# A change to a kernel

A Trainium2 kernel in Tile for eight cores. Each change is traced through the code before it is run; then its result is given, and at the end why.

## The inputs

From the reference program:

~~~python
kernel_name = 'mk_vit_tower_d1_tok_img1024_r4_9f3988'
~~~

The reference program's inputs, by name, type and shape, before any split over the cores:

~~~text
x: bfloat16 [4, 512, 256, 4]
L0_tok_weight: bfloat16 [256, 4]
L0_tok_weighted_sum: bfloat16 [256, 256]
L0_attn_W_qkv: bfloat16 [256, 768]
L0_attn_b_qkv: bfloat16 [768]
L0_attn_W_proj: bfloat16 [256, 256]
L0_attn_b_proj: bfloat16 [256]
L0_ffn_Wr: bfloat16 [256, 8]
L0_ffn_br: bfloat16 [8]
L0_ffn_W1: bfloat16 [8, 256, 1024]
L0_ffn_b1: bfloat16 [8, 1024]
L0_ffn_W2: bfloat16 [8, 1024, 256]
L0_ffn_b2: bfloat16 [8, 256]
~~~

## The kernel

This version passes the check below.

~~~python
import contextlib
import numpy as np
import ml_dtypes
from concourse import mybir
import concourse.bass as bass
from concourse.kernels.custom_comms import mesh
from concourse.libnrt import PhysicalAddress, get_dma_mask_from_physical, logical_to_physical_core_id
F = mybir.dt.float32
B = mybir.dt.bfloat16
I32 = mybir.dt.int32
AF = mybir.ActivationFunctionType
OP = mybir.AluOpType
AX = mybir.AxisListType
GROUPS = [list(range(8))]
BF = ml_dtypes.bfloat16
def input_shard_spec():
    return {"x": (("core_a", "core_b"), None, None, None)}
def _slopes():
    s = np.array([2.0 ** (-0.5 * (i + 1)) for i in range(16)], np.float32)
    return s.astype(BF).astype(np.float32)
def _constants():
    sl = _slopes()
    iloc = np.arange(256, dtype=np.float32)
    qc = np.zeros((2, 128, 4, 256), np.float32)
    kc = np.zeros((128, 4, 512), np.float32)
    for h in range(16):
        t, r = h // 4, 32 * (h % 4)
        for par in range(2):
            qc[par, r + 16, t, 128:] = sl[h]
            qc[par, r + 17, t, 128:] = -iloc[128:]
            qc[par, r + 18, t, :] = par * sl[h]
            qc[par, r + 19, t, :] = -iloc * par
        kc[r + 16, t, 0:128] = iloc[:128]
        kc[r + 17, t, 0:128] = sl[h]
        kc[r + 18, t, 256:] = iloc - 256
        kc[r + 19, t, 256:] = sl[h]
    p = np.arange(128)
    tri = np.minimum(p[None, :] - p[:, None], 0).astype(np.float32)
    slopes = np.array([2.0 ** (-0.5 * (i + 1)) for i in range(16)])
    decay = np.exp(slopes[None, :, None] * np.minimum(p[:, None, None] - p[None, None, :], 0)).astype(np.float32)
    eye = np.eye(128, dtype=np.float32)
    upper = (p[:, None] < p[None, :]).astype(np.float32)
    iota1 = np.broadcast_to(np.arange(1, 257, dtype=np.float32), (128, 256))
    misc = np.concatenate([eye, tri, upper, iota1], axis=1)
    pmask = np.zeros((8, 128, 8), np.float32)
    for r in range(8):
        pmask[r, :, :r] = 1.0
    return qc, kc, decay, misc, pmask
def kernel(tc, ins, outs):
    nc = tc.nc
    qc_np, kc_np, se_np, misc_np, pmask_np = _constants()
    qc_d = nc.inline_tensor(qc_np.astype(BF), name="c_qc")
    kc_d = nc.inline_tensor(kc_np.astype(BF), name="c_kc")
    se_d = nc.inline_tensor(se_np.astype(BF), name="c_se")
    misc_d = nc.inline_tensor(misc_np.astype(BF), name="c_misc")
    pmask_d = nc.inline_tensor(pmask_np, name="c_pmask")
    xin = ins["x"][:, :, :, :].rearrange("b t i d -> (b t) (i d)")
    with (
        tc.tile_pool(name="sb", bufs=1) as sb,
        tc.tile_pool(name="wk", bufs=2) as wk,
        nc.allow_non_contiguous_dma(reason="small bias vectors"),
        contextlib.ExitStack() as phase,
    ):
        pbig = phase.enter_context(tc.tile_pool(name="pbig", bufs=2, space=bass.MemoryType.PSUM))
        psm = phase.enter_context(tc.tile_pool(name="psm", bufs=2, space=bass.MemoryType.PSUM))
        pacc = phase.enter_context(tc.tile_pool(name="pacc", bufs=2, space=bass.MemoryType.PSUM))
        def big(shape, dt=F):
            return pbig.tile(shape, dt, name="big", tag="big")
        def sm(shape, dt=F):
            return psm.tile(shape, dt, name="sm", tag="sm")
        def acc(shape, dt=F):
            return pacc.tile(shape, dt, name="acc", tag="acc")
        ET = mybir.EngineType
        pid = nc.sync.partition_id()
        half = pid % 2
        identt = sb.tile([128, 128], B, name="identt")
        wsb = sb.tile([128, 2, 256], B, name="wsb")
        wsm = sb.tile([128, 2, 4], B, name="wsm")
        xs = [sb.tile([128, 2, 1024], B, name=f"x{hf}") for hf in range(2)]
        wqkv = sb.tile([128, 2, 768], B, name="wqkv")
        qc = sb.tile([128, 4, 256], B, name="qc")
        kc = sb.tile([128, 4, 512], B, name="kc")
        decay = sb.tile([128, 16, 128], B, name="decay")
        misc = sb.tile([128, 640], B, name="misc")
        bv = sb.tile([128, 2], B, name="bv")
        wproj = sb.tile([128, 2, 256], B, name="wproj")
        bproj = sb.tile([1, 256], B, name="bproj")
        bpc = sb.tile([128, 2], B, name="bpc")
        br = sb.tile([128, 8], B, name="br")
        wr = sb.tile([128, 2, 8], B, name="wr")
        pmask = sb.tile([128, 8], F, name="pmask")
        b1p = sb.tile([128, 1024], B, name="b1p")
        b1T = sb.tile([128, 8, 8], F, name="b1T")
        b2p = sb.tile([8, 256], B, name="b2p")
        w1 = [sb.tile([128, 2, 1024], B, name=f"w1_{e}") for e in range(8)]
        w2 = [sb.tile([128, 8, 256], B, name=f"w2_{e}") for e in range(8)]
        bqkv = ins["L0_attn_b_qkv"]
        junk = sb.tile([128, 512], B, name="junk")
        brow = sb.tile([1, 2, 16, 32], B, name="brow")
        quarter = sb.tile([1, 2], B, name="quarter")
        nc.vector.memset(junk[:], 0.0)
        nc.vector.memset(brow[:], 0.0)
        nc.vector.memset(quarter[:, 0:1], 0.25)
        nc.vector.memset(quarter[:, 1:2], 1.0)
        oT = sb.tile([128, 2, 768], B, name="oT")
        SW = sb.tile([128, 2, 768], B, name="SW")
        nc.vector.memset(b1p[:], 0.0)
        nc.vector.memset(SW[:], 0.0)
        every = [sb.tile([128, 8, 256], B, name=f"every{t}") for t in range(2)]
        wqk = sb.tile([128, 2, 2, 16, 32], B, name="wqk")
        nc.gpsimd.memset(wqk[:], 0.0)
        with tc.manual_schedule(engines={ET.SP}):
            nc.scalar.dma_start(out=identt[:], in_=misc_d[:, 0:128])
            nc.scalar.dma_start(out=wsb[:], in_=ins["L0_tok_weighted_sum"][:, :].rearrange("(b p) i -> p b i", p=128))
            nc.scalar.dma_start(out=wsm[:], in_=ins["L0_tok_weight"][:, :].rearrange("(b p) d -> p b d", p=128))
            for t in range(2):
                nc.sync.dma_start(out=xs[0][:, t, :], in_=xin[bass.ds(half * 256 + t * 128, 128), :])
            nc.sync.dma_start(out=xs[1][:], in_=xin[bass.ds((1 - half) * 256, 256), :].rearrange("(t p) f -> p t f", p=128))
            nc.scalar.dma_start(out=wqkv[:], in_=ins["L0_attn_W_qkv"][:, :].rearrange("(b p) f -> p b f", p=128))
            nc.sync.dma_start(out=qc[:], in_=qc_d[bass.ds(half, 1), :, :, :].rearrange("o p t q -> p (o t) q"))
            nc.scalar.dma_start(out=brow[:, :, :, 0:16], in_=bqkv[0:512].rearrange("(o w h d) -> o w h d", o=1, w=2, d=16))
            nc.sync.dma_start(out=kc[:], in_=kc_d[:, :, :])
            nc.sync.dma_start(out=bv[:], in_=bqkv[512:768].rearrange("(b p) -> p b", p=128))
            nc.sync.dma_start(out=decay[:], in_=se_d[:, :, :])
            nc.sync.dma_start(out=misc[:, 128:640], in_=misc_d[:, 128:640])
            nc.sync.dma_start(out=wproj[:], in_=ins["L0_attn_W_proj"][:, :].rearrange("(b p) f -> p b f", p=128))
            nc.sync.dma_start(out=bproj[:], in_=ins["L0_attn_b_proj"][:].rearrange("(o c) -> o c", o=1))
            nc.sync.dma_start(out=bpc[:], in_=ins["L0_attn_b_proj"][:].rearrange("(b p) -> p b", p=128))
            nc.sync.dma_start(out=br[:], in_=ins["L0_ffn_br"][:].partition_broadcast(128))
            nc.sync.dma_start(out=wr[:], in_=ins["L0_ffn_Wr"][:, :].rearrange("(b p) e -> p b e", p=128))
            nc.sync.dma_start(out=pmask[:], in_=pmask_d[bass.ds(pid, 1), :, :].rearrange("o p r -> (o p) r"))
            nc.sync.dma_start(out=b1p[0:8, :], in_=ins["L0_ffn_b1"][:, :])
            nc.sync.dma_start(out=b2p[:], in_=ins["L0_ffn_b2"][:, :])
            for e in range(8):
                nc.sync.dma_start(out=w1[e][:], in_=ins["L0_ffn_W1"][e, :, :].rearrange("(k p) h -> p k h", p=128))
                nc.sync.dma_start(out=w2[e][:], in_=ins["L0_ffn_W2"][e, :, :].rearrange("(k p) h -> p k h", p=128))
        ident = identt[:]
        upper = misc[:, 256:384]
        iota1 = misc[:, 384:640]
        dg = sb.tile([128, 2, 4, 128], B, name="dg")
        wsmf = sb.tile([128, 2, 4], F, name="wsmf")
        wt_hi = sb.tile([128, 2, 4, 256], B, name="wt_hi")
        va = sb.tile([128, 4, 16, 17], B, name="va")
        mhalf = sb.tile([128, 2], F, name="mhalf")
        bqkf = sb.tile([128, 2, 4], F, name="bqkf")
        hnT = sb.tile([128, 2, 512], B, name="hnT")
        hres = sb.tile([128, 2, 256], F, name="hres")
        qa = sb.tile([128, 4, 256], B, name="qa")
        ka = sb.tile([128, 4, 512], B, name="ka")
        wflat = wqk[:].rearrange("p c w h d -> p c w (h d)")
        wbb = sb.tile([128, 2, 128], B, name="wbb")
        ones = sb.tile([128, 128], B, name="ones")
        avg = sb.tile([128, 128], B, name="avg")
        wrc = sb.tile([128, 2, 8], F, name="wrc")
        wrs = sb.tile([128, 2, 2, 8], B, name="wrs")
        wpT = sb.tile([128, 2, 256], B, name="wpT")
        wpr = sb.tile([128, 2, 8], F, name="wpr")
        wprs = sb.tile([128, 2, 2, 8], B, name="wprs")
        wts_ = sb.tile([128, 2, 2, 4, 8], B, name="wts_")
        wtr = sb.tile([128, 2, 4, 8], F, name="wtr")
        wtrs = sb.tile([128, 2, 2, 4, 8], B, name="wtrs")
        lres = sb.tile([128, 2, 8], F, name="lres")
        def token_weights(ib, ob, ps):
            nc.tensor.matmul(ps, wsb[:, ob, ib * 128:(ib + 1) * 128], dg[:, ob], start=True, stop=True)
            return wt_hi[:, ib, :, ob * 128:(ob + 1) * 128]
        xT = {}
        def turn_x(hf, t, copy):
            xp = (sm if hf == 0 else acc)([128, 8, 128], B)
            for ib in range(2):
                for d in range(4):
                    src = xs[hf][:, t, :].rearrange("p (b i d) -> p b i d", b=2, d=4)[:, ib, :, d]
                    nc.tensor.transpose(xp[:, ib * 4 + d, :], src, ident)
            xT[hf, t] = sb.tile([128, 8, 128], B, name=f"xT{hf}{t}")
            copy(xT[hf, t][:], xp[:])
        hps, hns, pads = {}, {}, {}
        stat = {}
        def tokens(hf, t, pool, c0=0, c1=8):
            if c0 == 0:
                if hf == 1:
                    pads[t] = pool([128, 512])
                    hps[hf, t] = pads[t][:, 0:256]
                else:
                    hps[hf, t] = pool([128, 256])
            hp = hps[hf, t]
            for c in range(c0, c1):
                nc.tensor.matmul(hp[:], xT[hf, t][:, c, :], wt_hi[:, c // 4, c % 4, :], start=(c == 0), stop=(c == 7), skip_group_check=True)
        def moments(hf, t):
            hp = hps[hf, t]
            st = wk.tile([128, 6], F, name="st")
            mv = wk.tile([128, 2], F, name="mv")
            rstd = wk.tile([128, 1], F, name="rstd")
            nc.vector.bn_stats(st[:], hp[:])
            nc.vector.bn_aggr(mv[:], st[:])
            nc.vector.tensor_scalar(rstd[:], mv[:, 1:2], 1e-5, None, op0=OP.add)
            nc.gpsimd.tensor_tensor(rstd[:], rstd[:], mhalf[:, 0:1], op=OP.pow)
            stat[hf, t] = mv, rstd
        def moments1():
            st = wk.tile([128, 2, 6], F, name="st1")
            mv = wk.tile([128, 2, 2], F, name="mv1")
            rstd = wk.tile([128, 2], F, name="rstd1")
            for t in range(2):
                nc.vector.bn_stats(st[:, t, :], hps[1, t][:])
            yield
            for t in range(2):
                nc.vector.bn_aggr(mv[:, t, :], st[:, t, :])
            yield
            nc.vector.tensor_scalar(rstd[:], mv[:, :, 1], 1e-5, None, op0=OP.add)
            nc.gpsimd.tensor_tensor(rstd[:], rstd[:], mhalf[:, 0:2], op=OP.pow)
            for t in range(2):
                stat[1, t] = mv[:, t, :], rstd[:, t:t + 1]
            yield
        def normal(hf, t):
            hp, (mv, rstd) = hps[hf, t], stat[hf, t]
            hn = wk.tile([128, 256], B, name="hn")
            nc.vector.tensor_scalar(hn[:], hp[:], mv[:, 0:1], rstd[:], op0=OP.subtract, op1=OP.mult)
            hns[hf, t] = hn
        def turn_h(hf, t):
            tp = (big if hf == 0 else sm)([128, 2, 128], B)
            for cb in range(2):
                nc.tensor.transpose(tp[:, cb, :], hns[hf, t][:, cb * 128:(cb + 1) * 128], ident)
            c0 = hf * 256 + t * 128
            nc.vector.tensor_copy(hnT[:, :, c0:c0 + 128], tp[:])
        def queries(t, pool=sm):
            ps = pool([128, 256])
            for cb in range(2):
                nc.tensor.matmul(ps[:], wflat[:, cb, 0, t * 128:(t + 1) * 128], hnT[:, cb, 0:256], start=(cb == 0), stop=(cb == 1))
            nc.vector.scalar_tensor_tensor(qa[:, t, :], ps[:], bqkf[:, 0, t:t + 1], qc[:, t, :], op0=OP.add, op1=OP.add)
        def keys(hf, t, pool=sm):
            ps = pool([128, 256])
            cs = slice(hf * 256, hf * 256 + 256)
            for cb in range(2):
                nc.tensor.matmul(ps[:], wflat[:, cb, 1, t * 128:(t + 1) * 128], hnT[:, cb, cs], start=(cb == 0), stop=(cb == 1))
            nc.vector.scalar_tensor_tensor(ka[:, t, cs], ps[:], bqkf[:, 1, t:t + 1], kc[:, t, cs], op0=OP.add, op1=OP.add)
        def values(hf, copy):
            ps = sm([128, 2, 256])
            for t in range(2):
                for cb in range(2):
                    c0 = hf * 256 + t * 128
                    nc.tensor.matmul(ps[:, t, :], hnT[:, cb, c0:c0 + 128], wqkv[:, cb, 512:768], start=(cb == 0), stop=(cb == 1))
            copy(va[:, hf * 2:hf * 2 + 2, :, 0:16], ps[:].rearrange("p t (h d) -> p t h d", d=16))
        pv, pw = [], []
        pts = {}
        def router_weights():
            ps = sm([128, 8])
            for cb in range(2):
                nc.tensor.matmul(ps[:], avg[:], wr[:, cb, :], start=(cb == 0), stop=(cb == 1))
            for cb in range(2):
                nc.vector.tensor_tensor(wrc[:, cb, :], wr[:, cb, :], ps[:], op=OP.subtract)
            nc.vector.tensor_copy(wrs[:, :, 0, :], wrc[:])
            nc.vector.tensor_tensor(wrs[:, :, 1, :], wrc[:], wrs[:, :, 0, :], op=OP.subtract)
            tp = sm([128, 2, 256], B)
            for a in range(2):
                for b in range(2):
                    nc.tensor.transpose(tp[:, b, a * 128:(a + 1) * 128], wproj[:, a, b * 128:(b + 1) * 128], ident)
            nc.vector.tensor_copy(wpT[:], tp[:])
        def expert_bias():
            ps = sm([128, 8, 8])
            for hb in range(8):
                nc.tensor.matmul(ps[:, hb, :], b1p[0:8, hb * 128:(hb + 1) * 128], identt[0:8, 0:8], start=True, stop=True)
            nc.vector.tensor_copy(b1T[:], ps[:])
        def output_bias():
            ps = sm([128, 256])
            for cb in range(2):
                nc.tensor.matmul(ps[:], bv[:, cb:cb + 1].to_broadcast([128, 128]), wproj[:, cb, :], start=(cb == 0), stop=False)
            nc.tensor.matmul(ps[:], ones[0:1, :], bproj[:], start=False, stop=True)
            nc.vector.tensor_copy(obias[:], ps[:])
        def residual_fold():
            wt = wk.tile([128, 2, 4, 8], F, name="wt")
            nc.vector.tensor_tensor(wt[:], wsm[:].unsqueeze(3).to_broadcast([128, 2, 4, 8]), wrc[:].unsqueeze(2).to_broadcast([128, 2, 4, 8]), op=OP.mult)
            nc.vector.tensor_copy(wts_[:, :, 0], wt[:])
            nc.vector.tensor_tensor(wts_[:, :, 1], wt[:], wts_[:, :, 0], op=OP.subtract)
        def folds():
            p1 = big([128, 2, 8])
            p2 = sm([128, 2, 4, 8])
            for a in range(2):
                for b in range(2):
                    for i in range(2):
                        nc.tensor.matmul(p1[:, a, :], wpT[:, b, a * 128:(a + 1) * 128], wrs[:, b, i, :], start=(b == 0 and i == 0), stop=(b == 1 and i == 1))
            for ib in range(2):
                for ob in range(2):
                    for i in range(2):
                        nc.tensor.matmul(p2[:, ib], wsb[:, ob, ib * 128:(ib + 1) * 128], wts_[:, ob, i], start=(ob == 0 and i == 0), stop=(ob == 1 and i == 1))
            nc.vector.tensor_copy(wpr[:], p1[:])
            nc.vector.tensor_copy(wtr[:], p2[:])
            nc.vector.tensor_copy(wprs[:, :, 0, :], wpr[:])
            nc.vector.tensor_copy(wtrs[:, 0], wtr[:])
            nc.vector.tensor_tensor(wprs[:, :, 1, :], wpr[:], wprs[:, :, 0, :], op=OP.subtract)
            nc.vector.tensor_tensor(wtrs[:, 1], wtr[:], wtrs[:, 0], op=OP.subtract)
        rl = []
        def residual_logits(q):
            if q == 0:
                rl.append(big([128, 2, 8]))
            ps = rl[0]
            for c in range(8):
                for i in range(2):
                    nc.tensor.matmul(ps[:, q, :], xT[0, q][:, c, :], wtrs[:, i, c // 4, c % 4, :], start=(c == 0 and i == 0), stop=False)
            for i in range(2):
                for cb in range(2):
                    nc.tensor.matmul(ps[:, q, :], bv[:, cb:cb + 1].to_broadcast([128, 128]), wprs[:, cb, i, :], start=False, stop=False)
                    nc.tensor.matmul(ps[:, q, :], bpc[:, cb:cb + 1].to_broadcast([128, 128]), wrs[:, cb, i, :], start=False, stop=(i == 1 and cb == 1))
            if q == 1:
                nc.vector.tensor_copy(lres[:], ps[:])
        def stay1(n):
            for i in range(n):
                nc.tensor.matmul(pads[i % 2][:, 256:512], junk[:, 0:128], junk[:, 0:256], start=False, stop=False, skip_group_check=True)
        def stay(n):
            for i in range(n):
                nc.tensor.matmul(pw[i % 2][:, 272:512], junk[:, 0:128], junk[:, 0:240], start=False, stop=False, skip_group_check=True)
        def scores(hf, pair):
            t, g = pair // 2, (pair % 2) * 2
            pt = sb.tile([128, 2, 2, 256], B, name=f"pt{hf}{pair}", tag="pt", bufs=9)
            ps = big([128, 2, 2, 256])
            for k in range(2):
                for a in range(2):
                    r = 32 * (g + a)
                    nc.tensor.matmul(ps[:, a, k, :], ka[r:r + 32, t, (hf * 2 + k) * 128:(hf * 2 + k + 1) * 128], qa[r:r + 32, t, :], start=True, stop=True, tile_position=(r, 0))
            nc.scalar.activation(pt[:], ps[:], AF.Exp)
            pts[hf, pair] = pt
        def fade(pair):
                pt = pts[0, pair]
                dgl = pt[:].rearrange("p a k (s q) -> p a (k s) q", q=128)[:, :, 0::3, :]
                nc.gpsimd.tensor_tensor(dgl, dgl, decay[:, pair * 2:pair * 2 + 2, :].unsqueeze(2).to_broadcast([128, 2, 2, 128]), op=OP.mult)
        def weighted(hf, pair):
            pt = pts[hf, pair]
            for a in range(2):
                h = pair * 2 + a
                for q in range(2):
                    for k in range(2):
                        if len(pv) < 2:
                            pw.append(acc([128, 512]))
                            pv.append(pw[-1][:, 0:272].rearrange("p (h d) -> p h d", d=17))
                        nc.tensor.matmul(pv[q][:, h, :], pt[:, a, k, q * 128:(q + 1) * 128], va[:, hf * 2 + k, h, :], start=(hf == 0 and h == 0 and k == 0), stop=(hf == 1 and k == 1), skip_group_check=True)
        h2 = sb.tile([128, 2, 256], F, name="h2")
        xnb = sb.tile([128, 2, 256], B, name="xnb")
        st2 = sb.tile([128, 2, 6], F, name="st2")
        mv2 = sb.tile([128, 2, 2], F, name="mv2")
        rstd2 = sb.tile([128, 2], F, name="rstd2")
        lg = sb.tile([128, 2, 8], F, name="lg")
        lgc = sb.tile([128, 2, 8], F, name="lgc")
        rs = sb.tile([128, 2, 16], F, name="rs")
        y = sb.tile([128, 2, 256], B, name="y")
        yT = [sb.tile([128, 2, 128], B, name=f"yT{cb}") for cb in range(2)]
        obias = sb.tile([128, 256], F, name="obias")
        hhi = sb.tile([128, 2, 256], B, name="hhi")
        hlo = sb.tile([128, 2, 256], B, name="hlo")
        nmean = sb.tile([128, 2], F, name="nmean")
        nbias = sb.tile([128, 2], F, name="nbias")
        okm = sb.tile([128, 32], F, name="okm")
        okc = sb.tile([128, 1], F, name="okc")
        okb = sb.tile([128, 1], B, name="okb")
        bad = sb.tile([1, 4], I32, name="bad")
        lp = pp = okp = None
        def split_residual():
            nc.gpsimd.tensor_tensor(hres[:], hres[:], obias[:].unsqueeze(1).to_broadcast([128, 2, 256]), op=OP.add)
            nc.gpsimd.tensor_copy(hhi[:], hres[:])
            nc.gpsimd.tensor_tensor(hlo[:], hres[:], hhi[:], op=OP.subtract)
        def normalise(h0, h1):
            for q in range(2):
                nc.vector.reciprocal(rs[:, q, h0:h1], pv[q][:, h0:h1, 16])
            for q in range(2):
                nc.vector.tensor_tensor(y[:, q, h0 * 16:h1 * 16].rearrange("p (h d) -> p h d", d=16), pv[q][:, h0:h1, 0:16], rs[:, q, h0:h1].unsqueeze(2).to_broadcast([128, h1 - h0, 16]), op=OP.mult)
        def turn_y(cb, copy):
            tp = big([128, 2, 128], B)
            for q in range(2):
                nc.tensor.transpose(tp[:, q, :], y[:, q, cb * 128:(cb + 1) * 128], ident)
            copy(yT[cb][:], tp[:])
        def carry():
            for q in range(2):
                for i, part in enumerate((hhi, hlo)):
                    nc.tensor.matmul(pp[:, q, :], ident, part[:, q, :], start=(q == 0 and i == 0), stop=False, skip_group_check=True)
        def project(cb):
            for q in range(2):
                nc.tensor.matmul(pp[:, q, :], yT[cb][:, q, :], wproj[:, cb, :], start=False, stop=(cb == 1), skip_group_check=True)
            for q in range(2):
                for i in range(2):
                    nc.tensor.matmul(lp[:, q, :], yT[cb][:, q, :], wprs[:, cb, i, :], start=(cb == 0 and q == 0 and i == 0), stop=(cb == 1 and i == 1), skip_group_check=True)
        def check():
            yield nc.vector.tensor_scalar(okm[:], rs[:].rearrange("p q h -> p (q h)"), 1e-15, None, op0=OP.is_ge)
            yield nc.vector.scalar_tensor_tensor(okm[:], rs[:].rearrange("p q h -> p (q h)"), 1e15, okm[:], op0=OP.is_le, op1=OP.mult, accum_out=okc[:])
            yield nc.vector.tensor_copy(okb[:], okc[:])
            nc.tensor.matmul(okp, ones[:], okb[:], start=False, stop=True, skip_group_check=True)
            yield nc.vector.tensor_scalar(bad[:, 0:1], lp[0:1, 2, 0:1], 4095.5, None, op0=OP.is_lt)
        def moments2(ok):
            for q in range(2):
                nc.vector.bn_stats(st2[:, q, :], pp[:, q, :])
            nc.scalar.copy(h2[:], pp[:])
            if ok:
                next(ok)
            nc.vector.bn_aggr(mv2[:, 0, :], st2[:, 0, :])
            nc.vector.bn_aggr(mv2[:, 1, :], st2[:, 1, :])
            nc.vector.tensor_scalar(rstd2[:], mv2[:, :, 1], 1e-5, None, op0=OP.add)
            nc.gpsimd.tensor_tensor(rstd2[:], rstd2[:], mhalf[:, 0:2], op=OP.pow)
            nc.vector.tensor_scalar(nmean[:], mv2[:, :, 0], -1.0, None, op0=OP.mult)
            if ok:
                residual_logits(1)
            nc.vector.tensor_tensor(lgc[:], lp[:, 0:2, :], lres[:], op=OP.add)
        def spin(n, pool=big):
            wu = pool([128, 512])
            for i in range(n):
                nc.tensor.matmul(wu[:, 0:128], junk[:, 0:128], junk[:, 0:128], start=True, stop=True)
        def halves(out, in_):
            nc.scalar.copy(out[:, 0:4, :], in_[:, 0:4, :])
            nc.vector.tensor_copy(out[:, 4:8, :], in_[:, 4:8, :])
        with tc.manual_schedule(engines={ET.PE, ET.DVE, ET.Activation, ET.Pool}):
            wu = big([128, 512])
            for i in range(9):
                nc.tensor.matmul(wu[:], junk[:, 0:128], junk[:], start=True, stop=True)
            nc.gpsimd.memset(mhalf[:], -0.5)
            nc.vector.tensor_copy(wsmf[:], wsm[:])
            for ob in range(2):
                for d in range(4):
                    if ob == 1 and d >= 2:
                        nc.gpsimd.tensor_scalar(dg[:, ob, d, :], ident, wsmf[:, ob, d:d + 1], 0.0, op0=OP.mult, op1=OP.add)
                    else:
                        nc.vector.tensor_scalar(dg[:, ob, d, :], ident, wsmf[:, ob, d:d + 1], None, op0=OP.mult)
            for ob in range(2):
                for ib in range(2):
                    ps = (big, acc)[ob]([128, 512])
                    hi = token_weights(ib, ob, ps[:])
                    (nc.scalar.copy if ib == 0 else nc.vector.tensor_copy)(hi, ps[:])
            turn_x(0, 0, halves)
            turn_x(0, 1, halves)
            spin(6)
            nc.gpsimd.memset(va[:, :, :, 16:17], 1.0)
            for cb in range(2):
                nc.gpsimd.tensor_scalar(wqk[:, cb, 0, :, 0:16], wqkv[:, cb, 0:256].rearrange("p (h d) -> p h d", d=16), 0.25, 0.0, op0=OP.mult, op1=OP.add)
                nc.gpsimd.tensor_copy(wqk[:, cb, 1, :, 0:16], wqkv[:, cb, 256:512].rearrange("p (h d) -> p h d", d=16))
            nc.gpsimd.memset(ones[:], 1.0)
            nc.gpsimd.memset(oT[:], 0.0)
            tokens(0, 0, sm)
            moments(0, 0)
            tokens(0, 1, sm)
            moments(0, 1)
            turn_x(1, 0, nc.scalar.copy)
            bp = big([128, 2, 4])
            for w_ in range(2):
                for t in range(4):
                    nc.tensor.matmul(bp[:, w_, t:t + 1], brow[:, w_, t * 4:(t + 1) * 4, :], quarter[:, w_:w_ + 1], start=True, stop=True)
            nc.scalar.copy(bqkf[:], bp[:])
            turn_x(1, 1, nc.scalar.copy)
            normal(0, 0)
            normal(0, 1)
            for t in range(2):
                nc.scalar.copy(hres[:, t, :], hps[0, t][:])
            nc.gpsimd.memset(avg[:], 1.0 / 256.0)
            nc.gpsimd.memset(wbb[:], 0.0)
            for t in range(2):
                nc.gpsimd.memset(every[t][:], 0.0)
            turn_h(0, 0)
            tokens(1, 0, acc, 0, 3)
            turn_h(0, 1)
            tokens(1, 0, acc, 3, 6)
            queries(0)
            keys(0, 0)
            queries(1, big)
            tokens(1, 0, acc, 6, 8)
            tokens(1, 1, acc, 0, 2)
            scores(0, 0)
            fade(0)
            keys(0, 1)
            scores(0, 1)
            tokens(1, 1, acc, 2, 5)
            scores(0, 2)
            tokens(1, 1, acc, 5, 8)
            scores(0, 3)
            fade(1)
            m1 = moments1()
            next(m1)
            queries(2)
            next(m1)
            keys(0, 2)
            next(m1)
            stay1(3)
            queries(3)
            scores(0, 4)
            fade(2)
            keys(0, 3)
            stay1(3)
            scores(0, 5)
            fade(3)
            normal(1, 0)
            normal(1, 1)
            scores(0, 6)
            fade(4)
            turn_h(1, 0)
            turn_h(1, 1)
            scores(0, 7)
            fade(5)
            keys(1, 0)
            values(0, nc.vector.tensor_copy)
            scores(1, 0)
            fade(6)
            keys(1, 1)
            weighted(0, 0)
            stay(2)
            scores(1, 1)
            fade(7)
            values(1, nc.vector.tensor_copy)
            weighted(0, 1)
            scores(1, 2)
            keys(1, 2)
            weighted(0, 2)
            weighted(0, 3)
            scores(1, 3)
            keys(1, 3)
            weighted(0, 4)
            expert_bias()
            stay(2)
            scores(1, 4)
            output_bias()
            weighted(0, 5)
            weighted(1, 0)
            stay(2)
            scores(1, 5)
            split_residual()
            weighted(0, 6)
            weighted(1, 1)
            weighted(1, 2)
            scores(1, 6)
            router_weights()
            residual_fold()
            weighted(0, 7)
            weighted(1, 3)
            stay(2)
            scores(1, 7)
            weighted(1, 4)
            stay(2)
            weighted(1, 5)
            normalise(0, 8)
            pp = sm([128, 2, 256])
            folds()
            carry()
            weighted(1, 6)
            weighted(1, 7)
            normalise(8, 16)
            turn_y(0, nc.scalar.copy)
            ok = check()
            next(ok)
            residual_logits(0)
            turn_y(1, nc.vector.tensor_copy)
            lp = sm([128, 3, 8])
            okp = lp[:, 2, 0:1]
            project(0)
            next(ok)
            next(ok)
            project(1)
            moments2(ok)
            spin(8)
        def exact_attention():
            tri = sb.tile([128, 4, 128], F, name="tri", tag="ptf", bufs=1)
            for hh in range(4):
                nc.vector.tensor_scalar(tri[:, hh, :], misc[:, 128:256], 2.0 ** (-0.5 * (hh + 1)), None, op0=OP.mult)
            qt = sb.tile([128, 256], B, name="qt", tag="pt", bufs=9)
            kt = sb.tile([128, 512], B, name="kt", tag="pt", bufs=9)
            with tc.For_i(0, 4, 1) as t:
                nc.vector.tensor_copy(qt[:], qa[:, bass.ds(t, 1), :].rearrange("p o q -> p (o q)"))
                nc.vector.tensor_copy(kt[:], ka[:, bass.ds(t, 1), :].rearrange("p o k -> p (o k)"))
                for hh in range(4):
                    r = 32 * hh
                    for q in range(2):
                        ps = big([128, 512])
                        nc.tensor.matmul(ps[:], qt[r:r + 32, q * 128:(q + 1) * 128], kt[r:r + 32, :], start=True, stop=True, tile_position=(r, 0))
                        dia = ps[:, q * 128:(q + 1) * 128]
                        nc.vector.tensor_tensor(dia, dia, tri[:, hh, :], op=OP.add)
                        mx = wk.tile([128, 1], F, name="mx")
                        nc.vector.reduce_max(mx[:], ps[:], axis=AX.X)
                        nc.vector.tensor_scalar(mx[:], mx[:], -1.0, None, op0=OP.mult)
                        pe = sb.tile([128, 512], B, name="pe", tag="pt", bufs=9)
                        nc.scalar.activation(pe[:], ps[:], AF.Exp, bias=mx[:])
                        tp = big([128, 4, 128], B)
                        for k in range(4):
                            nc.tensor.transpose(tp[:, k, :], pe[:, k * 128:(k + 1) * 128], ident)
                        pq = sb.tile([128, 4, 128], B, name="pq", tag="pt", bufs=9)
                        nc.vector.tensor_copy(pq[:], tp[:])
                        for k in range(4):
                            nc.tensor.matmul(pv[q][:, bass.ds(t * 4 + hh, 1), :], pq[:, k, :], va[:, k, bass.ds(t * 4 + hh, 1), :], start=(k == 0), stop=(k == 3))
                nc.vector.tensor_scalar(tri[:], tri[:], 0.25, None, op0=OP.mult)
        flag = nc.values_load(bad[0:1, 0:1], min_val=0, max_val=1, skip_runtime_bounds_check_because="a comparison gives 0 or 1")
        with tc.If(flag > 0):
            exact_attention()
            carry()
            normalise(0, 16)
            for cb in range(2):
                turn_y(cb, nc.vector.tensor_copy)
                project(cb)
            moments2(None)
        top = sb.tile([128, 2, 8], F, name="top")
        ntop = sb.tile([128, 2], F, name="ntop")
        ex = sb.tile([128, 2, 8], F, name="ex")
        sel = sb.tile([128, 2, 8], B, name="sel")
        wts = sb.tile([128, 2, 8], F, name="wts")
        wsum = sb.tile([128, 2], F, name="wsum")
        rank1 = sb.tile([128, 2, 8], F, name="rank1")
        cnt = sb.tile([128, 8], F, name="cnt")
        cnti = sb.tile([1, 8], I32, name="cnti")
        offi = sb.tile([1, 8], I32, name="offi")
        scan = sb.tile([1, 8], F, name="scan")
        zero8 = sb.tile([1, 8], F, name="zero8")
        nc.gpsimd.memset(zero8[:], 0.0)
        warm = sb.tile([1, 1], F, name="warm")
        with tc.manual_schedule(engines={ET.PE, ET.DVE, ET.Activation}):
            nc.vector.tensor_tensor(nbias[:], nmean[:], rstd2[:], op=OP.mult)
            nc.scalar.activation(xnb[:, 0, :], h2[:, 0, :], AF.Identity, bias=nbias[:, 0:1], scale=rstd2[:, 0:1])
            for q in range(2):
                nc.vector.scalar_tensor_tensor(lg[:, q, :], lgc[:, q, :], rstd2[:, q:q + 1], br[:], op0=OP.mult, op1=OP.add)
            for q in range(2):
                nc.vector.max(top[:, q, :], lg[:, q, :])
            for q in range(2):
                nc.vector.tensor_scalar(sel[:, q, :], lg[:, q, :], top[:, q, 1:2], None, op0=OP.is_ge)
            spin(10)
            rk = sm([128, 3, 8])
            nc.tensor.matmul(rk[:, 2, :], ones[:], sel[:, 0, :], start=True, stop=False)
            nc.tensor.matmul(rk[:, 2, :], ones[:], sel[:, 1, :], start=False, stop=True)
            nc.tensor.matmul(rk[:, 0, :], upper, sel[:, 0, :], start=True, stop=True)
            nc.tensor.matmul(rk[:, 1, :], ones[:], sel[:, 0, :], start=True, stop=False)
            nc.tensor.matmul(rk[:, 1, :], upper, sel[:, 1, :], start=False, stop=True)
            spin(6)
            nc.vector.tensor_scalar(ntop[:], top[:, :, 0], -1.0, None, op0=OP.mult)
            nc.vector.tensor_scalar(xnb[:, 1, :], h2[:, 1, :], mv2[:, 1, 0:1], rstd2[:, 1:2], op0=OP.subtract, op1=OP.mult)
            for q in range(2):
                nc.scalar.activation(ex[:, q, :], lg[:, q, :], AF.Exp, bias=ntop[:, q:q + 1])
            nc.scalar.activation(warm[:], ex[0:1, 1, 0:1], AF.Gelu)
            nc.vector.tensor_scalar(cnti[:], rk[0:1, 2, :], 1.0, None, op0=OP.max)
            nc.vector.tensor_copy(cnt[:], rk[:, 2, :])
            nc.vector.scalar_tensor_tensor(rank1[:], rk[:, 0:2, :], 1.0, sel[:], op0=OP.add, op1=OP.mult)
        cnt_all = sb.tile([128, 8, 8], F, name="cnt_all")
        mesh.tile_mesh_allgather_device(tc, cnt_all[:], cnt[:], "R p f -> S p R f", replica_groups=GROUPS)
        phase.close()
        pm = phase.enter_context(tc.tile_pool(name="pm", bufs=1, space=bass.MemoryType.PSUM, reuse_waits="tile"))
        pn = [nc.tensor.shape_register(e) for e in range(16)]
        an = [nc.scalar.shape_register(e) for e in range(16)]
        dn = [nc.vector.shape_register(e) for e in range(8)]
        vals = {}
        def load_counts(et):
            _, vals[et] = nc.values_load_multi_w_load_instructions(cnti[0:1, :], engines=[et], min_val=1, max_val=256, skip_runtime_bounds_check_because="counts of 256 tokens, raised to at least 1")
        def set_shapes(eng, regs, et, e0, step):
            v = vals[et][e0 % 8:e0 % 8 + 4]
            eng.move_shape(regs[e0:e0 + 4], [[(1, n), (step, 2)] if step else [(int(e0 < 8), n)] for n in v])
        def offsets():
            yield nc.vector.tensor_tensor_scan(scan[:], cnt[0:1, :], zero8[:], 0.0, op0=OP.add, op1=OP.add)
            yield nc.vector.tensor_tensor(scan[:], scan[:], cnt[0:1, :], op=OP.subtract)
            yield nc.vector.tensor_scalar(offi[:], scan[:], 512.0, None, op0=OP.min)
        offs = {}
        def load_offsets(et):
            _, offs[et] = nc.values_load_multi_w_load_instructions(offi[0:1, :], engines=[et], min_val=0, max_val=512, skip_runtime_bounds_check_because="lowered to at most 512")
        wb = sb.tile([128, 2, 128], F, name="wb")
        S = sb.tile([128, 8, 2, 256], B, name="S")
        ST = sb.tile([128, 8, 128], B, name="ST")
        osb = sb.tile([128, 4, 256], B, name="osb")
        ots = [sb.tile([128, 2, 256], B, name=f"ots{i}") for i in range(2)]
        for i in range(2):
            nc.gpsimd.memset(ots[i][:], 0.0)
        xgs = [sb.tile([128, 2, 256], B, name=f"xgs{i}") for i in range(2)]
        gT = [sb.tile([128, 8, 256], B, name=f"gT{i}") for i in range(2)]
        def select(e):
            for t in range(2):
                nc.vector.tensor_scalar(S[:, e, t, :], iota1, rank1[:, t, e:e + 1], None, op0=OP.is_equal)
        def weigh(e, eng, et):
            for t in range(2):
                if eng is nc.gpsimd:
                    eng.tensor_scalar(SW[:, t, bass.ds(offs[et][e], 256)], S[:, e, t, :], wb[:, t, e:e + 1], 0.0, op0=OP.mult, op1=OP.add)
                else:
                    eng.tensor_scalar(SW[:, t, bass.ds(offs[et][e], 256)], S[:, e, t, :], wb[:, t, e:e + 1], None, op0=OP.mult)
        tmp = sb.tile([128, 8, 8], F, name="tmp")
        base = sb.tile([128, 8], F, name="base")
        gr = sb.tile([128, 2, 8], F, name="gr")
        def gates():
            for q in range(2):
                yield nc.vector.scalar_tensor_tensor(wts[:, q, :], ex[:, q, :], 1.0, sel[:, q, :], op0=OP.mult, op1=OP.mult, accum_out=wsum[:, q:q + 1])
            yield nc.vector.reciprocal(wsum[:], wsum[:])
            yield nc.vector.tensor_tensor(wts[:], wts[:], wsum[:].unsqueeze(2).to_broadcast([128, 2, 8]), op=OP.mult)
        def keep():
            yield nc.vector.tensor_tensor(tmp[:], cnt_all[:].rearrange("p r e -> p e r"), pmask[:].unsqueeze(1).to_broadcast([128, 8, 8]), op=OP.mult)
            yield nc.vector.reduce_sum(base[:], tmp[:], axis=AX.X)
            yield nc.vector.tensor_tensor(gr[:], rank1[:], base[:].unsqueeze(1).to_broadcast([128, 2, 8]), op=OP.add)
            yield nc.vector.scalar_tensor_tensor(wb[:, :, 0:8], gr[:], 512.0, wts[:], op0=OP.is_le, op1=OP.mult)
        fin = pm.tile([128, 2, 256], F, name="fin")
        state = {}
        def gather(e):
            xg = pm.tile([128, 2, 256], F, name="xg", tag="xg", bufs=1)
            for cb in range(2):
                for t in range(2):
                    nc.tensor.matmul(xg[:, cb, :].shape_from_register(pn[e]), xnb[:, t, cb * 128:(cb + 1) * 128], S[:, e, t, :].shape_from_register(pn[e]), start=(t == 0), stop=(t == 1))
            nc.vector.tensor_copy(xgs[e % 2][:].shape_from_register(dn[e]), xg[:].shape_from_register(dn[e]))
        def first(e):
            for u in range(4):
                hp = pm.tile([128, 2, 256], F, name="hp", tag="hp", bufs=4)
                for k in range(2):
                    hb = u * 2 + k
                    o = hp[:, k, :].shape_from_register(pn[e])
                    if u < 0:
                        nc.tensor.matmul(o, b1p[:, hb * 128:(hb + 1) * 128], ident[:, e:e + 1].to_broadcast([128, 256]).shape_from_register(pn[8 + e]), start=True, stop=False)
                    for cb in range(2):
                        nc.tensor.matmul(o, w1[e][:, cb, hb * 128:(hb + 1) * 128], xgs[e % 2][:, cb, :].shape_from_register(pn[e]), start=(u >= 0 and cb == 0), stop=(cb == 1))
                if u < 0:
                    nc.scalar.activation(gT[e % 2][:, u * 2:(u + 1) * 2, :].shape_from_register(an[8 + e]), hp[:].shape_from_register(an[8 + e]), AF.Gelu)
                    continue
                for k in range(2):
                    hb = u * 2 + k
                    nc.scalar.activation(gT[e % 2][:, hb, :].shape_from_register(an[e]), hp[:, k, :].shape_from_register(an[e]), AF.Gelu, bias=b1T[:, hb, e:e + 1])
        def second(e):
            op_ = pm.tile([128, 2, 256], F, name="op", tag="op", bufs=2)
            for cb in range(2):
                for hb in range(8):
                    nc.tensor.matmul(op_[:, cb, :].shape_from_register(pn[e]), w2[e][:, hb, cb * 128:(cb + 1) * 128], gT[e % 2][:, hb, :].shape_from_register(pn[e]), start=(hb == 0), stop=(hb == 7))
            nc.vector.tensor_copy(ots[e % 2][:].shape_from_register(dn[e]), op_[:].shape_from_register(dn[e]))
        def place(e):
            nc.vector.tensor_copy(oT[:, :, bass.ds(offs[ET.DVE][e], 256)], ots[e % 2][:])
        wTp = sb.tile([128, 2, 128], B, name="wTp")
        with tc.manual_schedule(engines={ET.PE, ET.DVE, ET.Activation, ET.Pool}):
            load_counts(ET.PE)
            set_shapes(nc.tensor, pn, ET.PE, 0, 0)
            set_shapes(nc.tensor, pn, ET.PE, 8, 0)
            load_counts(ET.Activation)
            set_shapes(nc.scalar, an, ET.Activation, 0, 0)
            set_shapes(nc.scalar, an, ET.Activation, 8, 256)
            set_shapes(nc.scalar, an, ET.Activation, 4, 0)
            set_shapes(nc.scalar, an, ET.Activation, 12, 256)
            off_, gate_, keep_ = offsets(), gates(), keep()
            select(0)
            load_counts(ET.DVE)
            set_shapes(nc.vector, dn, ET.DVE, 0, 256)
            gather(0)
            select(1)
            set_shapes(nc.tensor, pn, ET.PE, 4, 0)
            set_shapes(nc.tensor, pn, ET.PE, 12, 0)
            next(off_)
            next(gate_)
            first(0)
            select(2)
            next(off_)
            gather(1)
            next(gate_)
            next(off_)
            next(gate_)
            select(3)
            gather(2)
            next(gate_)
            load_offsets(ET.Pool)
            set_shapes(nc.vector, dn, ET.DVE, 4, 256)
            load_offsets(ET.DVE)
            next(keep_)
            for i in range(1, 9):
                if i < 8:
                    first(i)
                if i < 6:
                    gather(i + 2)
                if i == 1:
                    next(keep_)
                if 1 <= i < 5:
                    select(i + 3)
                if i == 1:
                    next(keep_)
                if i == 8:
                    sp = pm.tile([128, 8, 128], B, name="xg", tag="xg", bufs=1)
                    for j in range(8):
                        nc.tensor.transpose(sp[:, j, :], SW[:, j % 2, (j // 2) * 128:(j // 2 + 1) * 128], ident)
                    nc.scalar.copy(ST[:], sp[:])
                if i == 1:
                    next(keep_)
                    nc.gpsimd.tensor_copy(wbb[:, :, 0:8], wb[:, :, 0:8])
                if 1 <= i < 5:
                    for e in range(0 if i == 1 else i + 3, i + 4):
                        weigh(e, nc.gpsimd, ET.Pool)
                second(i - 1)
                place(i - 1)
                if i == 6:
                    tp = pm.tile([128, 2, 128], B, name="xg", tag="xg", bufs=1)
                    for t in range(2):
                        nc.tensor.transpose(tp[:, t, :], wbb[:, t, :], ident)
                    nc.scalar.copy(wTp[:], tp[:])
                if i == 7:
                    for t in range(2):
                        nc.tensor.matmul(fin[:, t, :], wTp[0:8, t, :], b2p[:], start=(t == 0), stop=False, skip_group_check=True)
            for h in range(2):
                tr = pm.tile([128, 2, 256], B, name="hp", tag="hp", bufs=4)
                for j in range(4):
                    b = h * 2 + j // 2
                    nc.tensor.transpose(tr[:, j // 2, (j % 2) * 128:(j % 2 + 1) * 128], oT[:, j % 2, b * 128:(b + 1) * 128], ident)
                (nc.vector.tensor_copy, nc.scalar.copy)[h](osb[:, h * 2:h * 2 + 2, :], tr[:])
            res = [sb.tile([128, 256], B, name=f"res{t}") for t in range(2)]
            for t in range(2):
                for b in range(4):
                    nc.tensor.matmul(fin[:, t, :], ST[:, b * 2 + t, :], osb[:, b, :], start=False, stop=(b == 3), skip_group_check=True)
                nc.vector.tensor_tensor(res[t][:], fin[:, t, :], h2[:, t, :], op=OP.add)
        with tc.collective(replica_groups=GROUPS, shared_outs=[e[:] for e in every], sems=2) as cc:
            for arm in tc.SwitchCoreId([ET.Pool]):
                chip = arm.logical - arm.logical % 8
                phys = [logical_to_physical_core_id(chip + r, arm.node_id_4) for r in range(8)]
                rank = arm.logical % 8
                if rank == 0:
                    cc.wait_entry_barrier(synchronizes=[e[:] for e in every])
                    total = sum(get_dma_mask_from_physical(p, phys[0]).bit_count() for p in phys[1:])
                    for t in range(2):
                        cc.wait_inc(cc.sems[t], total, acquire=[every[t][:]])
                else:
                    to = PhysicalAddress.from_phys(phys[0], node_id=arm.node_id_4)
                    for t in range(2):
                        cc.remote_dma(
                            every[t][:, rank, :], res[t][:], remote_sem=cc.sems[t], pid=to.pnc, routing_id=to.rid,
                            dma_engine_mask=get_dma_mask_from_physical(phys[rank], phys[0]),
                        )
        rows = outs[0][:, :, :].rearrange("b t c -> (b t) c").rearrange("(r t p) c -> t p r c", t=2, p=128)
        for t in range(2):
            nc.sync.dma_start(out=rows[t][:, 0, :], in_=res[t][:])
        for t in range(2):
            (nc.sync, nc.scalar)[t].dma_start(out=rows[t][:, 1:8, :], in_=every[t][:, 1:8, :])
~~~

## The check

Each version is built for the chip and then run in the instruction-level simulator with its race detector on. The run must end, and the outputs must be finite and agree with the reference within bounds. A version can fail by a data race, a semaphore race, a deadlock, NaN or inf, wrong values, a read of memory that it has not written, or a refusal by the build. The simulator fills memory that was never written with NaN and refuses most reads of bytes that still belong to an earlier tile. Tile gives a tile its slot at its first write; tiles of one tag take their slots in the order in which the code first writes them, while other ready work may be reordered; a deadlock over slots is found when the kernel is built.

## Change 1, to the kernel above

~~~diff
--- before.py
+++ after.py
@@ -504,7 +504,6 @@
             scores(1, 3)
             keys(1, 3)
             weighted(0, 4)
-            expert_bias()
             stay(2)
             scores(1, 4)
             output_bias()
@@ -545,6 +544,7 @@
             next(ok)
             project(1)
             moments2(ok)
+            expert_bias()
             spin(8)
         def exact_attention():
             tri = sb.tile([128, 4, 128], F, name="tri", tag="ptf", bufs=1)
@@ -688,11 +688,11 @@
                 for k in range(2):
                     hb = u * 2 + k
                     o = hp[:, k, :].shape_from_register(pn[e])
-                    if u < 0:
+                    if u < 2:
                         nc.tensor.matmul(o, b1p[:, hb * 128:(hb + 1) * 128], ident[:, e:e + 1].to_broadcast([128, 256]).shape_from_register(pn[8 + e]), start=True, stop=False)
                     for cb in range(2):
-                        nc.tensor.matmul(o, w1[e][:, cb, hb * 128:(hb + 1) * 128], xgs[e % 2][:, cb, :].shape_from_register(pn[e]), start=(u >= 0 and cb == 0), stop=(cb == 1))
-                if u < 0:
+                        nc.tensor.matmul(o, w1[e][:, cb, hb * 128:(hb + 1) * 128], xgs[e % 2][:, cb, :].shape_from_register(pn[e]), start=(u >= 2 and cb == 0), stop=(cb == 1))
+                if u < 2:
                     nc.scalar.activation(gT[e % 2][:, u * 2:(u + 1) * 2, :].shape_from_register(an[8 + e]), hp[:].shape_from_register(an[8 + e]), AF.Gelu)
                     continue
                 for k in range(2):
~~~

### Trace

1. The hunks, in order.
   - Hunk 1 removes `expert_bias()` after `weighted(0, 4)`. That takes away one tile of PSUM tag `sm` (`bufs=2`), eight matmuls and one copy to `b1T`.
   - Hunk 2 adds `expert_bias()` after `moments2(ok)` and before `spin(8)`. It takes the same `sm` tile, now behind `pp` and `lp`.
   - Hunk 3 changes `u < 0` to `u < 2` three times in `first(e)`. For u = 0, 1 the bias comes from a matmul with `b1p`, `ident` and `pn[8 + e]`, and one Gelu covers both halves through `an[8 + e]`. For u = 2, 3 `b1T` is still used.

2. Hunk 1: does anything between the old and new places read `b1T`? Its only reader is `first(e)`, in a later block, so data order survives. The `sm` sequence there loses one tile: `keys(1, 3)` is now followed by `output_bias`, the two tiles of `router_weights`, and `folds`. Each of these is consumed by a copy or add on VectorE soon after, so the slots keep turning over. This removal closes.

3. Hunk 2: the `sm` tiles in order of first write near the end of the block.
   - `pp = sm([128, 2, 256])` is called before `folds()`, but slots come at first write. `p2` in `folds` is written first, and then `carry()` writes `pp`.
   - `lp = sm([128, 3, 8])` is first written in `project(0)` by the `lp[:, q, :]` matmul. `p2` has been read by then, by `nc.vector.tensor_copy(wtr[:], p2[:])`, so its slot can serve `lp`.
   - `turn_y`, `residual_logits` and `spin` use `big`, so no other `sm` tile comes between.
   
   After `project(0)` the two `sm` slots hold `pp` and `lp`.

4. Does `expert_bias()`, called next, find a slot? Its line is `ps = sm([128, 8, 8])`, first written by the hb = 0 matmul. It needs `pp` or `lp` to be released. A release depends on all accessors of the tile, so the remaining accessors decide. `moments2(ok)` reads `pp` in `bn_stats` and `nc.scalar.copy(h2[:], pp[:])`, and reads `lp` in `lgc`. Those are earlier and would be harmless.

5. Later accessors exist. The block `with tc.If(flag > 0):` calls `carry()`, which writes `pp[:, q, :]`. It calls `project(cb)`, which writes `pp` and `lp`. It then calls `moments2(None)`, which reads `pp` in `bn_stats` and `lp[:, 0:2, :]` in `lgc`. Both tiles are the same Python objects, so both last accesses lie inside the If, after the new `expert_bias`. Neither slot is free before the If ends.

6. Could the matmuls of `expert_bias` simply run after the If? They sit inside `with tc.manual_schedule(engines={ET.PE, ET.DVE, ET.Activation, ET.Pool})`, where PE keeps the written order. The If contains PE matmuls of `carry` and `project` that are written later, and an If is scheduled as one unit. So `ps` waits for a release after the If, while the If, though outside that block, stands behind `ps`: its `big` tiles come after that of `spin(8)`, which the kept order puts behind `expert_bias`. That is a cycle for all eight matmuls, starting with hb = 0. In the earlier order the next `sm` tile after `lp` is `rk`, first written after the If, where both releases are possible. This does not depend on the run-time flag, because the If is traced whatever its value.

7. Hunk 3, bias operand: `b1p` has rows 0–7 loaded and the rest zeroed by `memset`, and column e of `ident` selects row e, giving b1. `pn[8 + e]` has step 0 and count n for the broadcast; registers 8–11 are set before `first(0)` and 12–15 before `first(4)`. All stand filled.

8. Hunk 3, accumulation: k = 0 issues bias with `start=True`, then two W1 matmuls with `start=False`. k = 1 then starts in the same bank. The Trainium skill's PSUM page states that `first_mm` clears bits, not data, so the finished k = 0 half remains.

9. Hunk 3, activation: `an[8 + e]` is `[(1, n), (256, 2)]`, which matches two rows of 256 in `gT` and `hp`. Columns beyond n are not read. Activation registers 8–15 are all set before `first(0)`. These values agree with the bias form.

10. Weighing: the arithmetic of the third hunk holds. The moved `expert_bias` asks for a third `sm` tile while `pp` and `lp` are held until inside the If. That wait can be met on no schedule, so the build should report a deadlock over slots before anything is simulated.

Verdict before the run: it deadlocks (chance of passing: 4 in 100).

### Result

The version deadlocked.

~~~text
concourse.bass_interp.DeadlockException: Deadlock detected!
Tile sm_910 (needed by I-911, InstMatmult from kernel.py::259) is waiting for a slot of tag 'sm' (without tag= or offset=, a tile's tag is its name) of pool 'psm' (bufs=2); all of that tag's slots are held by sm_776, sm_859.
If the tiles on a line above must be live at the same time, raise bufs= for their tag or give some of them another tag.
Core 0, ins I-912, InstMatmult from kernel.py::259 deadlocked waiting for instruction I-911, InstMatmult from kernel.py::259 to start in instruction I-912
Core 0, ins I-913, InstMatmult from kernel.py::259 deadlocked waiting for instruction I-911, InstMatmult from kernel.py::259 to start in instruction I-913
Core 0, ins I-915, InstMatmult from kernel.py::259 deadlocked waiting for instruction I-913, InstMatmult from kernels/tile_own_a
~~~

## Trying a fix

Steps 3 to 6 found it: `sm_910`, first written by I-911, is the moved `expert_bias` tile, and the holders `sm_776` and `sm_859` are `pp` and `lp`. A repair must supply a slot outside `sm`; `big` holds nothing used inside the If, while `acc` holds both `pw` tiles.

~~~diff
--- before.py
+++ after.py
@@ -255,5 +255,5 @@
             nc.vector.tensor_copy(wpT[:], tp[:])
         def expert_bias():
-            ps = sm([128, 8, 8])
+            ps = big([128, 8, 8])
             for hb in range(8):
                 nc.tensor.matmul(ps[:, hb, :], b1p[0:8, hb * 128:(hb + 1) * 128], identt[0:8, 0:8], start=True, stop=True)
~~~

The last earlier `big` tiles are `rl[0]`, done with the `lres` copy in `moments2(ok)`, and that of `turn_y(1)`, copied to `yT`. Both can be released before `expert_bias`, and its tile is released by the `b1T` copy. A 256-byte row fits the 4 KiB slot, so the PSUM total is unchanged. The remaining risk is the third hunk: its shape registers and bias matmuls check out on paper. Chance of passing: 91 in 100.

The patched version passed the check.

The run confirms that `big` has a slot for the late `expert_bias()` and that the kernel then meets the check; it was not run on a chip. The patch cures the fault for the check and keeps all three hunks, the late place included. `spin(8)` now shares the slots of `big` with one more tile. That a repair "must" supply a slot outside `sm` was too strict: the early place of the call, as in the first version, also has a slot, but going back to it would undo the first two hunks. In this run the third hunk passed together with the rest, so this run does not prove it alone.

## Why change 1 failed

The rule comes from the message and from how Tile releases a tile: a tile of a tag with two slots cannot be first written while two tiles with later accesses hold both, if those accesses must follow the new tile in a kept order. Before the change, the early call of `expert_bias()` stood ahead of the first writes of `pp` and `lp`, and its copy to `b1T` freed its slot.

On a chip. The build stops while the instructions are being ordered, so no program exists and nothing reaches a chip.

The trace in hindsight. The forecast was right, and by the real cause. Steps 4 to 6 decided it.

Step 1 is false in one count: `u < 0` becomes `u < 2` twice, and the third change turns `u >= 0` into `u >= 2`. Step 2 gives the order of `sm` tiles correctly, but "a copy or add" is not true of the first tile of `router_weights`, which is read by two subtractions on VectorE. Neither slip touches the verdict.

The patched version keeps the `u < 2` form and meets the check, so the forms that steps 7 to 9 accept hold in the simulator; that says nothing of a chip.

To carry over. When a call that takes a tile is moved within a manually ordered block, list which tiles of its tag already hold slots there and where their last access stands, including accesses inside a later If.
